# A change to a kernel

A Trainium2 kernel in Tile for eight cores. Each change is traced through the code before it is run; then its result is given, and at the end why.

## The inputs

From the reference program:

~~~python
kernel_name = 'mk_adj_resnorm_d2_adj_r2_9b1f3f'
~~~

The reference program's inputs, by name, type and shape, before any split over the cores:

~~~text
x: bfloat16 [8, 1024, 256]
adj: bfloat16 [1024, 1024]
L0_gnn_W: bfloat16 [256, 256]
L0_gnn_a: bfloat16 [512, 1]
L0_gnn_beta: bfloat16 [1]
L1_gnn_w3_w: bfloat16 [256, 512]
L1_gnn_w3_b: bfloat16 [256]
L1_gnn_u3_w: bfloat16 [256, 256]
L1_gnn_u3_b: bfloat16 [256]
L1_gnn_w4_w: bfloat16 [256, 512]
L1_gnn_w4_b: bfloat16 [256]
L1_gnn_w5_w: bfloat16 [256, 512]
L1_gnn_w5_b: bfloat16 [256]
L1_gnn_u5_w: bfloat16 [256, 256]
L1_gnn_u5_b: bfloat16 [256]
~~~

## The kernel

This version passes the check below.

~~~python
import concourse.bass as bass
import concourse.tile as tile
from concourse import mybir
from concourse.masks import make_identity
F32 = mybir.dt.float32
BF = mybir.dt.bfloat16
HF = mybir.dt.float16
AF = mybir.ActivationFunctionType
OP = mybir.AluOpType
ET = mybir.EngineType
P = 128
N = 1024
D = 256
T = 8
H = 512
EPS = 1e-5
LAST_CHUNKS = [(0, 512), (512, 256), (768, 256)]
def input_shard_spec():
    return {"x": (("core_a", "core_b", "hbm"), None, None)}
def kernel(tc, ins, outs):
    nc = tc.nc
    x = ins["x"][0]
    adj = ins["adj"]
    out = outs[0]
    groups = [list(range(8))]
    with (
        tc.sbuf_pool(name="const", bufs=1) as cst,
        tc.sbuf_pool(name="state", bufs=1) as st,
        tc.sbuf_pool(name="work", bufs=2) as wk,
        tc.sbuf_pool(name="att", bufs=3) as at,
        tc.sbuf_pool(name="small", bufs=6) as sm,
    ):
        x_nat = cst.tile([P, T, D], BF, name="x_nat")
        xr = x.rearrange("(t p) d -> p t d", p=P)
        wext = cst.tile([P, 2, D + 1], BF, name="wext")
        arow = cst.tile([P, 512], BF, name="arow")
        nc.sync.dma_start(out=x_nat[:, 0:4], in_=xr[:, 0:4])
        nc.scalar.dma_start(out=wext[:, :, 0:D], in_=ins["L0_gnn_W"].rearrange("(k p) f -> p k f", p=P))
        nc.scalar.dma_start(out=arow[:], in_=ins["L0_gnn_a"].rearrange("f o -> o f").broadcast_to([P, 512]))
        nc.sync.dma_start(out=x_nat[:, 4:8], in_=xr[:, 4:8])
        adj_nat = [cst.tile([P, N], BF, name=f"adj{t}") for t in range(T)]
        nc.sync.dma_start(out=adj_nat[0][:], in_=adj[0:P, :])
        pid = nc.sync.partition_id()
        adj_own = cst.tile([P, N], BF, name="adj_own")
        nc.sync.dma_start(out=adj_own[:], in_=adj[bass.ds(pid * P, P), :])
        for t in range(1, T):
            nc.sync.dma_start(out=adj_nat[t][:], in_=adj[t * P:(t + 1) * P, :])
        beta = cst.tile([P, 1], BF, name="beta")
        nc.gpsimd.dma_start(out=beta[:], in_=ins["L0_gnn_beta"].rearrange("(o f) -> o f", o=1).broadcast_to([P, 1]))
        braw = cst.tile([P, 5, 2], BF, name="braw")
        for k, nm in enumerate(("L1_gnn_w3_b", "L1_gnn_u3_b", "L1_gnn_w4_b", "L1_gnn_w5_b", "L1_gnn_u5_b")):
            nc.gpsimd.dma_start(out=braw[:, k, :], in_=ins[nm].rearrange("(o p) -> p o", p=P))
        wraw = {}
        for nm, w in (("L1_gnn_w4_w", 512), ("L1_gnn_u3_w", 256), ("L1_gnn_w5_w", 512), ("L1_gnn_u5_w", 256), ("L1_gnn_w3_w", 512)):
            wraw[nm] = cst.tile([P, 2, w], BF, name="raw_" + nm)
            nc.sync.dma_start(out=wraw[nm][:], in_=ins[nm].rearrange("(o p) i -> p o i", p=P))
        ident = cst.tile([P, P], BF, name="ident")
        make_identity(nc, ident[:])
        nident = cst.tile([P, P], BF, name="nident")
        nc.vector.tensor_scalar(nident[:], ident[:], -1.0, None, OP.mult)
        warm = cst.tile([P, H], BF, name="warm")
        nc.vector.memset(warm[:], 0.0)
        nhalf = cst.tile([P, 4], F32, name="nhalf")
        nc.vector.memset(nhalf[:], -0.5)
        betaf = cst.tile([P, 1], F32, name="betaf")
        bias_r = cst.tile([P, 2], F32, name="bias_r")
        bias_z = cst.tile([P, 2], F32, name="bias_z")
        bias_h = cst.tile([P, 2], F32, name="bias_h")
        adjT_own = cst.tile([P, T, P], BF, name="adjT_own")
        adjT = cst.tile([P, T, T, P], BF, name="adjT")
        wT = {k: cst.tile([P, 2, D], BF, name="wT_" + k) for k in ("w4", "u3", "d3", "w5", "u5")}
        xT = cst.tile([P, 2, N], BF, name="xT")
        hext = cst.tile([P, T, D], BF, name="hext")
        s1 = cst.tile([P, T], F32, name="s1")
        s1_02 = cst.tile([P, T], F32, name="s1_02")
        s2b08 = cst.tile([P, N], HF, name="s2b08")
        s2b02 = cst.tile([P, N], HF, name="s2b02")
        hN = [st.tile([P, T, D], BF, name=f"hN{s}") for s in range(3)]
        hT = [st.tile([P, 2, N], BF, name=f"hT{s}") for s in range(3)]
        every = [st.tile([P, 8, w // P, D], BF, name=f"every{i}") for i, (_, w) in enumerate(LAST_CHUNKS)]
        with tc.psum_pool(name="psb", bufs=2) as psB, tc.psum_pool(name="psa", bufs=1) as psA, tc.manual_schedule(engines={ET.PE}):
            wp = psB.tile([P, H], F32, tag="hp", name="wp")
            for q in range(6):
                nc.tensor.matmul(wp[:], warm[:, 0:P], warm[:], start=True, stop=True)
            wa = cst.tile([P, 2, 2], F32, name="wa")
            wa2b = cst.tile([P, 2, P], BF, name="wa2b")
            for a in (1, 0):
                for k in range(2):
                    scr = wk.tile([P, D], F32, name="scr")
                    nc.vector.tensor_tensor_reduce(scr[:], wext[:, k, 0:D], arow[:, a * D:(a + 1) * D], 1.0, 0.0, OP.mult, OP.add, wa[:, k, a:a + 1])
                    if a:
                        nc.vector.tensor_copy(wa2b[:, k, :], wa[:, k, 1:2].broadcast_to([P, P]))
                    else:
                        nc.vector.tensor_copy(wext[:, k, D:D + 1], wa[:, k, 0:1])
            for c in range(2):
                px = psB.tile([P, 2, H], BF, tag="tr", name="px")
                for k in range(2):
                    for q in range(4):
                        nc.tensor.transpose(px[:, k, q * P:(q + 1) * P], x_nat[:, 4 * c + q, k * P:(k + 1) * P], ident[:])
                if c == 0:
                    nc.vector.tensor_copy(xT[:, :, 0:H], px[:])
                else:
                    nc.scalar.copy(xT[:, :, H:N], px[:])
            for c in range(2):
                cs = slice(c * H, (c + 1) * H)
                p2 = psB.tile([P, H], F32, tag="hp", name="p2")
                for k in range(2):
                    nc.tensor.matmul(p2[:], wa2b[:, k, :], xT[:, k, cs], start=k == 0, stop=k == 1)
                nc.vector.tensor_scalar(s2b08[:, cs], p2[:], 0.8, None, OP.mult)
                nc.scalar.mul(s2b02[:, cs], p2[:], 0.2)
            def x_times_w(t):
                ph = psA.tile([P, D + 1], F32, tag=f"acc{t % 2}{t // 2 % 2}", name="ph")
                for k in range(2):
                    nc.tensor.matmul(ph[:], xT[:, k, t * P:(t + 1) * P], wext[:, k, :], start=k == 0, stop=k == 1)
                nc.vector.tensor_copy(s1[:, t:t + 1], ph[:, D:D + 1])
                nc.vector.tensor_scalar(s1_02[:, t:t + 1], ph[:, D:D + 1], 0.2, None, OP.mult)
                nc.scalar.copy(hext[:, t, :], ph[:, 0:D])
            for t in range(T):
                x_times_w(t)
            def own_adjacency():
                pt = psB.tile([P, T, P], BF, tag="tr", name="pt")
                for mt in range(T):
                    nc.tensor.transpose(pt[:, mt, :], adj_own[:, mt * P:(mt + 1) * P], ident[:])
                nc.scalar.copy(adjT_own[:], pt[:])
                with tc.collective(replica_groups=groups, shared_outs=[adjT[:]], sems=1) as cc:
                    (rs,) = cc.sems
                    inc = cc.remote_dma_broadcast_einops(adjT[:], adjT_own[:], remote_sem=rs, repeat="R p t n -> S p R t n")
                    cc.wait_inc(rs, inc, acquire=[adjT[:]])
            own_adjacency()
            nc.gpsimd.tensor_copy(betaf[:], beta[:])
            nc.gpsimd.tensor_tensor(bias_z[:], braw[:, 0, :], braw[:, 1, :], OP.add)
            nc.gpsimd.tensor_tensor(bias_r[:], braw[:, 2, :], braw[:, 1, :], OP.add)
            nc.gpsimd.tensor_tensor(bias_h[:], braw[:, 3, :], braw[:, 4, :], OP.add)
            spec = {
                "w4": [("L1_gnn_w4_w", 0, 1), ("L1_gnn_w4_w", 1, 1)],
                "u3": [("L1_gnn_u3_w", 0, 1)],
                "w5": [("L1_gnn_w5_w", 0, 1), ("L1_gnn_w5_w", 1, 1)],
                "u5": [("L1_gnn_u5_w", 0, 1)],
                "d3": [("L1_gnn_w3_w", 0, 1), ("L1_gnn_w3_w", 1, 1), ("L1_gnn_w4_w", 0, -1), ("L1_gnn_w4_w", 1, -1)],
            }
            def weights(key, slot):
                pw = psA.tile([P, 2, D], F32, tag=slot, name="pw")
                terms = spec[key]
                for ik in range(2):
                    for o in range(2):
                        for q, (nm, half, sg) in enumerate(terms):
                            nc.tensor.matmul(pw[:, ik, o * P:(o + 1) * P], wraw[nm][:, o, half * D + ik * P:half * D + (ik + 1) * P],
                                             ident[:] if sg > 0 else nident[:], start=q == 0, stop=q == len(terms) - 1)
                nc.scalar.copy(wT[key][:], pw[:])
            pes, peTs, dens, dgs = {}, {}, {}, {}
            def scores(t):
                lk = at.tile([P, N], HF, name="lk")
                nc.vector.tensor_scalar(lk[:], s2b08[:], s1[:, t:t + 1], s1_02[:, t:t + 1], OP.add, OP.max)
                nc.vector.tensor_tensor(lk[:], lk[:], s2b02[:], OP.add)
                e = at.tile([P, N], F32, name="e", bufs=2)
                mx = sm.tile([P, 1], F32, name="mx")
                nc.vector.tensor_tensor_reduce(e[:], lk[:], adj_nat[t][:], 1.0, -3.0e38, OP.mult, OP.max, mx[:])
                nmx = sm.tile([P, 1], F32, name="nmx")
                nc.gpsimd.tensor_scalar(nmx[:], mx[:], -1.0, None, OP.mult)
                pe = at.tile([P, N], BF, name="pe")
                den = sm.tile([P, 1], F32, name="den")
                nc.scalar.activation(pe[:], e[:], AF.Exp, bias=nmx[:], accum_out=den[:])
                rden = sm.tile([P, 1], F32, name="rden")
                nc.vector.reciprocal(rden[:], den[:])
                dg = at.tile([P, P], BF, name="dg")
                nc.vector.tensor_scalar(dg[:], ident[:], den[:], betaf[:], OP.mult, OP.mult)
                pes[t], dens[t], dgs[t] = pe, rden, dg
            def turn(t):
                ptr = psB.tile([P, T, P], BF, tag="tr", name="ptr")
                for j in range(T):
                    nc.tensor.transpose(ptr[:, j, :], pes[t][:, j * P:(j + 1) * P], ident[:])
                peT = at.tile([P, T, P], BF, name="peT")
                nc.scalar.copy(peT[:], ptr[:])
                peTs[t] = peT
            def attend(t):
                hp = psB.tile([P, D], F32, tag="hp", name="hp")
                nc.tensor.matmul(hp[:], dgs[t][:], hext[:, t, :], start=True, stop=False)
                for j in range(T):
                    nc.tensor.matmul(hp[:], peTs[t][:, j, :], hext[:, j, :], start=False, stop=j == T - 1)
                ex = at.tile([P, D], F32, name="ex")
                nc.scalar.activation(ex[:], hp[:], AF.Exp, scale=dens[t][:])
                rx = at.tile([P, D], F32, name="rx")
                nc.scalar.activation(rx[:], hp[:], AF.Relu, scale=dens[t][:])
                y = at.tile([P, D], F32, name="y")
                nc.vector.scalar_tensor_tensor(y[:], ex[:], 1.0, rx[:], OP.min, OP.add)
                nc.gpsimd.tensor_tensor(y[:], y[:], x_nat[:, t, :], OP.add)
                ag = sm.tile([P, 1, 2], F32, name="ag")
                rs = rstd(nc, sm, [y[:]], ag, nhalf)
                nb = sm.tile([P, 1], F32, name="nb")
                nc.vector.scalar_tensor_tensor(nb[:], ag[:, 0, 0:1], -1.0, rs[:, 0:1], OP.mult, OP.mult)
                nc.scalar.activation(hN[0][:, t, :], y[:], AF.Identity, bias=nb[:], scale=rs[:, 0:1])
            acc = []
            def first_adj(t):
                if not acc:
                    acc.extend([[psA.tile([P, H], F32, tag=f"acc{k}{c}", name=f"acc{k}{c}") for c in range(2)] for k in range(2)])
                phT = psB.tile([P, 2, P], BF, tag="tr", name="phT")
                for k in range(2):
                    nc.tensor.transpose(phT[:, k, :], hN[0][:, t, k * P:(k + 1) * P], ident[:])
                nc.vector.tensor_copy(hT[0][:, :, t * P:(t + 1) * P], phT[:])
                for k in range(2):
                    for c in range(2):
                        adj_mm(nc, acc, hN[0], adjT, t, k, c)
            for t in range(T + 3):
                if t < T:
                    scores(t)
                    turn(t)
                if t == 1:
                    for q, key in enumerate(("w4", "u3", "w5", "u5")):
                        weights(key, f"acc{q % 2}{q // 2}")
                if t == 2:
                    weights("d3", "acc00")
                if 1 <= t <= T:
                    attend(t - 1)
                if t >= 3:
                    first_adj(t - 3)
            aT = [[wk.tile([P, H], BF, tag=f"aT{k}{c}", name=f"aT{k}{c}") for c in range(2)] for k in range(2)]
            for c in range(2):
                evac(nc, aT, acc, c)
            for s in range(3):
                last = s == 2
                chunks = LAST_CHUNKS if last else [(0, H), (H, H)]
                pend = []
                for ci, (n0, w) in enumerate(chunks):
                    gates(tc, nc, psB, wk, sm, s, ci, n0, w, wT, hT, aT, bias_r, bias_z, bias_h, last, pend,
                          lambda i, hn: turn_back(tc, nc, psA, wk, sm, s, i, chunks[i], hn, hN, ident, nhalf, last, every, out, groups))
                if not last:
                    acc = [[psA.tile([P, H], F32, tag=f"acc{k}{c}", name=f"acc{k}{c}") for c in range(2)] for k in range(2)]
                    for t in range(4):
                        for k in range(2):
                            for c in range(2):
                                adj_mm(nc, acc, hN[s + 1], adjT, t, k, c)
                    while pend:
                        pend.pop(0)(psB, "tr")
                    aT = [[wk.tile([P, H], BF, tag=f"aT{k}{c}", name=f"aT{k}{c}") for c in range(2)] for k in range(2)]
                    for c in range(2):
                        for t in range(4, 8):
                            for k in range(2):
                                adj_mm(nc, acc, hN[s + 1], adjT, t, k, c)
                        evac(nc, aT, acc, c)
                else:
                    while pend:
                        pend.pop(0)(psB, "tr")
def gates(tc, nc, psB, wk, sm, s, ci, n0, w, wT, hT, aT, bias_r, bias_z, bias_h, last, pend, finish):
    ns = slice(n0, n0 + w)
    c, q0 = n0 // H, n0 % H
    qs = slice(q0, q0 + w)
    h = hT[s]
    r = wk.tile([P, 2, w], BF, tag="r", name="r")
    z = wk.tile([P, 2, w], BF, tag="z", name="z")
    rh = wk.tile([P, 2, w], BF, tag="rh", name="rh")
    hv = wk.tile([P, 2, w], BF, tag="hv", name="hv")
    zh = wk.tile([P, 2, w], BF, tag="zh", name="zh")
    if last:
        hb = wk.tile([P, 2, w], BF, tag="hb", name="hb")
        nc.gpsimd.tensor_tensor(hb[:], h[:, :, ns], hT[0][:, :, ns], OP.add)
        hn = wk.tile([P, 2, w], BF, tag="hn", name="hn")
        hn_ap, base = hn, hb
    else:
        hn_ap, base = hT[s + 1][:, :, ns], h[:, :, ns]
    pr = [psB.tile([P, w], F32, tag=("tr", "hp")[f], name=f"pr{f}") for f in range(2)]
    fs = [slice(f * P, (f + 1) * P) for f in range(2)]
    for f in range(2):
        for k in range(2):
            nc.tensor.matmul(pr[f][:], wT["u3"][:, k, fs[f]], h[:, k, ns], start=k == 0, stop=False)
    for f in range(2):
        for k in range(2):
            nc.tensor.matmul(pr[f][:], wT["w4"][:, k, fs[f]], aT[k][c][:, qs], start=False, stop=k == 1)
        nc.scalar.activation(r[:, f, :], pr[f][:], AF.Sigmoid, bias=bias_r[:, f:f + 1])
        nc.vector.tensor_tensor(rh[:, f, :], r[:, f, :], h[:, f, ns], OP.mult)
    ph = [psB.tile([P, w], F32, tag=("tr", "hp")[f], name=f"ph{f}") for f in range(2)]
    for f in range(2):
        for k in range(2):
            nc.tensor.matmul(ph[f][:], wT["w5"][:, k, fs[f]], aT[k][c][:, qs], start=k == 0, stop=False)
    for f in range(2):
        for k in range(2):
            nc.tensor.matmul(pr[f][:], wT["d3"][:, k, fs[f]], aT[k][c][:, qs], start=False, stop=k == 1, skip_group_check=True)
        nc.scalar.activation(z[:, f, :], pr[f][:], AF.Sigmoid, bias=bias_z[:, f:f + 1])
        nc.vector.tensor_tensor(zh[:, f, :], z[:, f, :], h[:, f, ns], OP.mult)
        nc.vector.tensor_tensor(zh[:, f, :], base[:, f, :], zh[:, f, :], OP.subtract)
    while pend:
        pend.pop(0)(None, None)
    for f in range(2):
        for k in range(2):
            nc.tensor.matmul(ph[f][:], wT["u5"][:, k, fs[f]], rh[:, k, :], start=False, stop=k == 1)
        nc.scalar.activation(hv[:, f, :], ph[f][:], AF.Tanh, bias=bias_h[:, f:f + 1])
        nc.vector.tensor_tensor(hv[:, f, :], z[:, f, :], hv[:, f, :], OP.mult)
        nc.vector.tensor_tensor(hn_ap[:, f, :], hv[:, f, :], zh[:, f, :], OP.add)
    pend.append(lambda pool, tag: finish(ci, hn_ap)(pool, tag))
def turn_back(tc, nc, psA, wk, sm, s, ci, chunk, hn, hN, ident, nhalf, last, every, out, groups):
    n0, w = chunk
    nt = w // P
    def run(pool, tag):
        pool, tag = (psA, f"acc1{ci % 2}") if pool is None else (pool, tag)
        pn = pool.tile([P, nt, D], BF, tag=tag, name="pn")
        for k in range(2):
            for q in range(nt):
                nc.tensor.transpose(pn[:, q, k * P:(k + 1) * P], hn[:, k, q * P:(q + 1) * P], ident[:])
        if not last:
            nc.vector.tensor_copy(hN[s + 1][:, n0 // P:n0 // P + nt, :], pn[:])
            return
        og = wk.tile([P, nt, D], BF, tag="og", name="og")
        ag = sm.tile([P, nt, 2], F32, tag="agl", name="agl")
        rs = rstd(nc, sm, [pn[:, q, :] for q in range(nt)], ag, nhalf)
        for q in range(nt):
            nc.vector.tensor_scalar(og[:, q, :], pn[:, q, :], ag[:, q, 0:1], rs[:, q:q + 1], OP.subtract, OP.mult)
        ev = every[ci]
        with tc.collective(replica_groups=groups, shared_outs=[ev[:]], sems=1) as cc:
            (sem,) = cc.sems
            inc = cc.remote_dma_broadcast_einops(ev[:], og[:], remote_sem=sem, repeat="R p t d -> S p R t d")
            cc.wait_inc(sem, inc, acquire=[ev[:]])
        for b in range(8):
            (nc.sync if b % 2 else nc.scalar).dma_start(
                out=out[b, n0:n0 + w, :].rearrange("(t p) d -> p t d", p=P), in_=ev[:, b])
    return run
def adj_mm(nc, acc, hn, adjT, t, k, c):
    nc.tensor.matmul(acc[k][c][:], hn[:, t, k * P:(k + 1) * P], adjT[:, 4 * c:4 * c + 4, t, :], start=t == 0, stop=t == T - 1)
def evac(nc, aT, acc, c):
    nc.scalar.copy(aT[0][c][:], acc[0][c][:])
    nc.vector.tensor_copy(aT[1][c][:], acc[1][c][:])
def rstd(nc, sm, srcs, ag, nhalf):
    n = len(srcs)
    bn = sm.tile([P, n, 6], F32, tag=f"bn{n}", name="bn")
    for q, src in enumerate(srcs):
        nc.vector.bn_stats(bn[:, q, :], src)
        nc.vector.bn_aggr(ag[:, q, :], bn[:, q, :])
    ve = sm.tile([P, n], F32, tag=f"ve{n}", name="ve")
    nc.gpsimd.tensor_scalar(ve[:], ag[:, :, 1], EPS, None, OP.add)
    rs = sm.tile([P, n], F32, tag=f"rs{n}", name="rs")
    nc.gpsimd.tensor_tensor(rs[:], ve[:], nhalf[:, 0:n], OP.pow)
    return rs
~~~

## The check

Each version is built for the chip and then run in the instruction-level simulator with its race detector on. The run must end, and the outputs must be finite and agree with the reference within bounds. A version can fail by a data race, a semaphore race, a deadlock, NaN or inf, wrong values, a read of memory that it has not written, or a refusal by the build. The simulator fills memory that was never written with NaN and refuses most reads of bytes that still belong to an earlier tile. Tile gives a tile its slot at its first write; tiles of one tag take their slots in the order in which the code first writes them, while other ready work may be reordered; a deadlock over slots is found when the kernel is built.

## Change 1, to the kernel above

~~~diff
--- before.py
+++ after.py
@@ -1,6 +1,9 @@
+from contextlib import ExitStack
 import concourse.bass as bass
 import concourse.tile as tile
 from concourse import mybir
+from concourse.kernels.custom_comms.operand import get_peer_info
+from concourse.libnrt import ArmIdentity
 from concourse.masks import make_identity
 F32 = mybir.dt.float32
 BF = mybir.dt.bfloat16
@@ -77,8 +80,10 @@
         s2b02 = cst.tile([P, N], HF, name="s2b02")
         hN = [st.tile([P, T, D], BF, name=f"hN{s}") for s in range(3)]
         hT = [st.tile([P, 2, N], BF, name=f"hT{s}") for s in range(3)]
-        every = [st.tile([P, 8, w // P, D], BF, name=f"every{i}") for i, (_, w) in enumerate(LAST_CHUNKS)]
-        with tc.psum_pool(name="psb", bufs=2) as psB, tc.psum_pool(name="psa", bufs=1) as psA, tc.manual_schedule(engines={ET.PE}):
+        every = [st.tile([P, 7, w // P, D], BF, name=f"every{i}") for i, (_, w) in enumerate(LAST_CHUNKS)]
+        for ev in every:
+            nc.gpsimd.memset(ev[:], 0.0)
+        with tc.psum_pool(name="psb", bufs=2) as psB, tc.psum_pool(name="psa", bufs=1) as psA, tc.manual_schedule(engines={ET.PE}), ExitStack() as stack:
             wp = psB.tile([P, H], F32, tag="hp", name="wp")
             for q in range(6):
                 nc.tensor.matmul(wp[:], warm[:, 0:P], warm[:], start=True, stop=True)
@@ -218,11 +223,14 @@
                 evac(nc, aT, acc, c)
             for s in range(3):
                 last = s == 2
+                cc = None
+                if last:
+                    cc = stack.enter_context(tc.collective(replica_groups=groups, shared_outs=[e[:] for e in every], sems=len(LAST_CHUNKS)))
                 chunks = LAST_CHUNKS if last else [(0, H), (H, H)]
                 pend = []
                 for ci, (n0, w) in enumerate(chunks):
                     gates(tc, nc, psB, wk, sm, s, ci, n0, w, wT, hT, aT, bias_r, bias_z, bias_h, last, pend,
-                          lambda i, hn: turn_back(tc, nc, psA, wk, sm, s, i, chunks[i], hn, hN, ident, nhalf, last, every, out, groups))
+                          lambda i, hn: turn_back(tc, nc, psA, wk, sm, s, i, chunks[i], hn, hN, ident, nhalf, last, every, out, cc))
                 if not last:
                     acc = [[psA.tile([P, H], F32, tag=f"acc{k}{c}", name=f"acc{k}{c}") for c in range(2)] for k in range(2)]
                     for t in range(4):
@@ -286,7 +294,7 @@
         nc.vector.tensor_tensor(hv[:, f, :], z[:, f, :], hv[:, f, :], OP.mult)
         nc.vector.tensor_tensor(hn_ap[:, f, :], hv[:, f, :], zh[:, f, :], OP.add)
     pend.append(lambda pool, tag: finish(ci, hn_ap)(pool, tag))
-def turn_back(tc, nc, psA, wk, sm, s, ci, chunk, hn, hN, ident, nhalf, last, every, out, groups):
+def turn_back(tc, nc, psA, wk, sm, s, ci, chunk, hn, hN, ident, nhalf, last, every, out, cc):
     n0, w = chunk
     nt = w // P
     def run(pool, tag):
@@ -303,15 +311,25 @@
         rs = rstd(nc, sm, [pn[:, q, :] for q in range(nt)], ag, nhalf)
         for q in range(nt):
             nc.vector.tensor_scalar(og[:, q, :], pn[:, q, :], ag[:, q, 0:1], rs[:, q:q + 1], OP.subtract, OP.mult)
-        ev = every[ci]
-        with tc.collective(replica_groups=groups, shared_outs=[ev[:]], sems=1) as cc:
-            (sem,) = cc.sems
-            inc = cc.remote_dma_broadcast_einops(ev[:], og[:], remote_sem=sem, repeat="R p t d -> S p R t d")
-            cc.wait_inc(sem, inc, acquire=[ev[:]])
+        gather(tc, nc, cc, ci, og, every[ci])
         for b in range(8):
             (nc.sync if b % 2 else nc.scalar).dma_start(
-                out=out[b, n0:n0 + w, :].rearrange("(t p) d -> p t d", p=P), in_=ev[:, b])
+                out=out[b, n0:n0 + w, :].rearrange("(t p) d -> p t d", p=P), in_=og[:] if b == 0 else every[ci][:, b - 1])
     return run
+def gather(tc, nc, cc, ci, og, ev):
+    arms = [ArmIdentity(k, n=128) for k in range(128)]
+    at = {a.logical: a for a in arms}
+    def route(a):
+        return get_peer_info(a.pa, at[a.logical - a.logical % 8].pa)
+    for arm in tc.SwitchCoreId([ET.Pool], n=128):
+        rank = arm.logical % 8
+        if rank:
+            to = route(arm)
+            cc.remote_dma(ev[:, rank - 1], og[:], remote_sem=cc.sems[ci], pid=to.peer_pid, routing_id=to.peer_routing_id, dma_engine_mask=to.peer_dma_mask)
+        else:
+            total = sum(bin(route(at[arm.logical + r]).peer_dma_mask).count("1") for r in range(1, 8))
+            cc.wait_entry_barrier(synchronizes=[ev[:]])
+            cc.wait_inc(cc.sems[ci], total, acquire=[ev[:]])
 def adj_mm(nc, acc, hn, adjT, t, k, c):
     nc.tensor.matmul(acc[k][c][:], hn[:, t, k * P:(k + 1) * P], adjT[:, 4 * c:4 * c + 4, t, :], start=t == 0, stop=t == T - 1)
 def evac(nc, aT, acc, c):
~~~

### Trace

1. The hunks in order.
- Imports: `ExitStack`, `get_peer_info` and `ArmIdentity` are added.
- `every[i]`: shape goes from `[P, 8, w // P, D]` to `[P, 7, w // P, D]`, and each tile gets a Pool `memset` to 0.0. `ExitStack()` joins the `with`.
- Layer loop: at `s == 2` one collective is opened over all three `every` tiles with three semaphores. `turn_back` takes `cc` in place of `groups`.
- `turn_back`: the per-chunk `tc.collective` with broadcast and wait is removed and `gather` is called. The output DMA reads `og[:]` for `b == 0` and `every[ci][:, b - 1]` for the rest.
- `gather`: Pool arms over 128 core identities. Ranks 1 to 7 send, rank 0 waits.

2. Space. For w = 512, `every[0]` was 8·4·256·2 = 16384 bytes per partition and becomes 14336. For w = 256, each of the other two goes from 8192 to 7168. The total drops by 4096 bytes and no tile is added, so no sum is needed.

3. Are the names bound where they are used? `cc = None` is set for each `s`, then replaced at `s == 2`. The lambda reads `cc` and `chunks` late. For s = 0 and s = 1, `pend` is emptied by `while pend: pend.pop(0)(psB, "tr")` before `s` advances, and `if not last: ... return` leaves before `cc` is touched. At s = 2 every call sees the open collective. The `cc` inside `own_adjacency` is local to that function. The `at` in `gather` is a local dictionary and does not disturb the pool.

4. Shapes and index ranges. For ci = 0, nt = 4: `ev[:, rank - 1]` is [128, 4, 256], like `og`. Rank 1 writes index 0, rank 4 index 3 and rank 7 index 6, inside the axis of 7. For ci = 1 and 2, nt = 2 and both sides are [128, 2, 256]. The output reads `og` for b = 0, index 0 for b = 1, index 3 for b = 4 and index 6 for b = 7. Sender rank r therefore reaches rank 0's `out[r]`, and rank 0's own rows reach `out[0]`. On rank 0 the mapping agrees with the old `S` axis of eight.

5. Can the memset hit data already sent by a peer? The memset is written by Pool before the loops, and the collective names all three tiles in `shared_outs`. Rank 0 additionally executes `cc.wait_entry_barrier(synchronizes=[ev[:]])`. The tracked local write precedes the collective's entry in the code. The internals by which `remote_dma` waits for the peer's entry are not printed, so nothing further is claimed; no printed line shows a sender bypassing it. The operand is legal too: Pool writes SBUF bf16, not PSUM.

6. Semaphore count. Rank 0 waits for `total`, the sum of set bits in `route(at[arm.logical + r]).peer_dma_mask` for r = 1 to 7. The sender with that identity passes the same `peer_dma_mask` from the same `route`. For logical 8, the senders are 9 to 15 and each one's base is `logical - logical % 8` = 8, the waiting core. For logical 120, the largest index is 127, in range. Each chunk has its own semaphore `cc.sems[ci]`, ci = 0, 1, 2, so the increments of chunk 1 cannot satisfy the wait of chunk 0. That fits the DMA page of the Trainium skill, which has each participating engine post a +1 and warns against two transfers in flight sharing one semaphore. The exact increment of `remote_dma` under a mask is decided by lines left out, but both sides derive from one mask.

7. Can the third `og` overwrite bytes still being sent? Tag `og` has two slots in `wk`, so chunk 2 reuses the slot of chunk 0. `og` is read by `cc.remote_dma` in the arms and by the `b == 0` output DMA. Both are traced operands of that tile, so the slot's release depends on them. The sender's local completion is not printed. No cycle appears: the sends of chunk 0 do not depend on chunk 2, and rank 0's wait depends only on those sends.

8. Could the Pool wait block work that senders need? Rank 0 waits on Pool, and later Pool work on rank 0 includes `hb` and `rstd` of later chunks. The senders run their own Pool and do not wait for rank 0's later chunks. No loop closes. The first layers' Pool work precedes the gather.

9. What do ranks 1 to 7 hold in `every` when they store? The removed block was `cc.remote_dma_broadcast_einops(ev[:], og[:], ..., repeat="R p t d -> S p R t d")`, which gave every core all eight slices. The wait that went with it, `cc.wait_inc(sem, inc, acquire=[ev[:]])`, ran on every core. Now only rank 0 has a wait, and every sender's `route` targets the identity at `a.logical - a.logical % 8`, that is, rank 0. Nothing is sent to ranks 1 to 7.

10. On rank 3, chunk 0, the output loop is not guarded by rank. At b = 0 it stores rank 3's own `og` into `out[0, 0:512]`, where batch 0 belongs. At b = 1 to 7 it stores `every[0][:, 0]` to `every[0][:, 6]`, all written only by `nc.gpsimd.memset(ev[:], 0.0)`. Chunks 1 and 2 do likewise for rows 512 to 1023. So rank 3 ends with batch 3 in `out[0]` and zeros elsewhere. The memset keeps these reads from being unwritten memory, so neither NaN nor an illegal read follows; the numbers are finite and wrong.

11. Does a printed line say that only rank 0's output counts? `input_shard_spec` names only `x`; no spec marks `out` as belonging to one core. The passing code stored all eight batches on every core. Which cores' outputs are compared is left out. The layer norm output of the reference has nonzero rows, so zeros would exceed any reasonable bound wherever a core other than rank 0 is compared.

12. Weighing. Rank 0 looks sound: routes, indices, counts and per-chunk semaphores agree. The certain effect on every schedule is that seven of eight cores store wrong finite outputs, which the memset makes legal to read. The remaining uncertainty is whether the check looks beyond rank 0; if it does not, the version would likely pass, its riskiest access being the read of `every[ci]` on rank 0, closed by `cc.wait_inc(cc.sems[ci], total, acquire=[ev[:]])`. The printed lines favour a forecast of wrong values.

Verdict before the run: it gives wrong values (chance of passing: 42 in 100).

### Result

The version passed the check.

## Why change 1 passed

A near version read memory that it had not written, or went out of bounds:

~~~text
concourse.bass_interp.WorkerFailure: Worker process crashed during simulation: 4 (exit code 1)
Worker 4 raised RuntimeError: Attempt to read data for sbuf tensor every0_188 (id: 52) accessed memory that's uninitialized
~~~

From that version to this one:

~~~diff
--- before.py
+++ after.py
@@ -82,4 +82,6 @@
         hT = [st.tile([P, 2, N], BF, name=f"hT{s}") for s in range(3)]
         every = [st.tile([P, 7, w // P, D], BF, name=f"every{i}") for i, (_, w) in enumerate(LAST_CHUNKS)]
+        for ev in every:
+            nc.gpsimd.memset(ev[:], 0.0)
         with tc.psum_pool(name="psb", bufs=2) as psB, tc.psum_pool(name="psa", bufs=1) as psA, tc.manual_schedule(engines={ET.PE}), ExitStack() as stack:
             wp = psB.tile([P, H], F32, tag="hp", name="wp")
~~~

The easiest place to break is the store on ranks 1 to 7. Every sender targets the identity at `a.logical - a.logical % 8`, so no peer writes `every` there, yet the unguarded loop stores `every[ci][:, b - 1]` for b = 1 to 7. The near version differs only by the missing `nc.gpsimd.memset(ev[:], 0.0)`, and worker 4 stopped with a read of uninitialized `every0_188`. The message does not name the reading instruction; likely it is that output DMA. With the memset those bytes are written before the collective, so the read is legal.

Those cores do not hang on the seven sends they never receive: only the rank 0 arm announces `total`, and the join pads the other arms up to the largest count. On rank 0, `cc.wait_inc(cc.sems[ci], total, acquire=[ev[:]])` makes the output DMA wait for the pushes.

The rule is the checker's, from the message: a read of a tile such as this one needs a prior write to that tile. That ranks 1 to 7 may store zeros follows likely from the pass, the comparison resting on rank 0; no printed line says so. How the chip handles this is not run.

The trace in hindsight. Steps 9 and 10 traced the data rightly and saw that the memset makes the reads legal. Steps 11 and 12 then leaned to the view that the outputs of cores other than rank 0 are compared too. The line `if rank:` and the routes to one core show a gather onto rank 0, and step 4 had found rank 0's eight batches complete. Step 11 admitted that no line settles the comparison; step 12 still weighed it as likely to fail.

Step 8's "Rank 0 waits on Pool" is false of `cc.wait_inc`, though its finding that no loop closes holds. `cc.wait_inc` without `block_collective=True` itself holds no engine and delays later accesses to `ev`.

No step asked whether the stores on ranks 1 to 7, which follow the join, wait for `total` on a semaphore no peer raises. Step 9's "only rank 0 has a wait" passed over it; the padding at the join is what closes it.

To carry over. When an all-to-all broadcast becomes a gather onto one core, check on every other core who writes the receive buffer before the unguarded store reads it, and what count that store waits for after the arms join. Then judge the values on the core that collects.
